# A change to a kernel

A Trainium2 kernel in raw Bass. Each change is traced through the code before it is run; then its result is given, and at the end why.

## The inputs

From the reference program:

~~~python
kernel_name = 'mk_dlrm_tower_d1_rec_r8_b3b5a1'
~~~

The reference program's inputs, by name, type and shape:

~~~text
dense_ctx: float32 [2048, 16]
ids: int32 [2048, 32]
tbl_0: float32 [1250, 16]
tbl_1: float32 [1250, 16]
tbl_2: float32 [1000, 16]
tbl_3: float32 [1000, 16]
tbl_4: float32 [125000, 16]
tbl_5: float32 [1000, 16]
tbl_6: float32 [12500, 16]
tbl_7: float32 [12500, 16]
tbl_8: float32 [12500, 16]
tbl_9: float32 [12500, 16]
tbl_10: float32 [1250, 16]
tbl_11: float32 [12500, 16]
tbl_12: float32 [12500, 16]
tbl_13: float32 [125000, 16]
tbl_14: float32 [125000, 16]
tbl_15: float32 [125000, 16]
tbl_16: float32 [1000, 16]
tbl_17: float32 [125000, 16]
tbl_18: float32 [125000, 16]
tbl_19: float32 [125000, 16]
tbl_20: float32 [125000, 16]
tbl_21: float32 [125000, 16]
tbl_22: float32 [12500, 16]
tbl_23: float32 [125000, 16]
tbl_24: float32 [12500, 16]
tbl_25: float32 [12500, 16]
tbl_26: float32 [1000, 16]
tbl_27: float32 [1000, 16]
tbl_28: float32 [1250, 16]
tbl_29: float32 [12500, 16]
tbl_30: float32 [1250, 16]
tbl_31: float32 [125000, 16]
W_top1: float32 [512, 512]
b_top1: float32 [512]
W_top2: float32 [512, 256]
b_top2: float32 [256]
W_top3: float32 [256, 1]
~~~

## The kernel

This version passes the check below.

~~~python
from collections import namedtuple
from contextlib import ExitStack
import concourse.bass as bass
from concourse import mybir
P = 128
TILES = 2
SLOTS = 2 * TILES
GATHER_ALSO = (3,)
PRODS = 2
ROUND = float(3 * 2 ** 22)
F32 = mybir.dt.float32
BF16 = mybir.dt.bfloat16
F16 = mybir.dt.float16
I32 = mybir.dt.int32
ALU = mybir.AluOpType
ACT = mybir.ActivationFunctionType
AX_X = mybir.AxisListType.X
Kind = namedtuple("Kind", "name fields first rows outer inner number")
def pair_blocks(fields, column):
    sizes = (fields // 2, fields // 4, fields // 8, fields // 8)
    portions, ends = [], []
    for size in sizes:
        first = sum(sizes[:len(portions)])
        blocks = [(0, first, 1, first, size)] if first else []
        width = size // 2
        while width:
            repeats = size // (2 * width)
            if repeats < width:
                for at in range(first, first + size, 2 * width):
                    blocks.append((at, at + width, 1, width, width))
            else:
                for j in range(width):
                    blocks.append((first, first + width + j, repeats, width, 1))
            width //= 2
        portions.append([])
        for lower, upper, repeats, width, height in blocks:
            portions[-1].append((lower, upper, repeats, width, height, column))
            column += repeats * width * height
        ends.append(first + size)
    return portions, ends, column
def free(turn, signals=1):
    return signals * (turn + 1)
def done(turn, signals=1, buffers=1):
    return signals * (turn + 1 + buffers)
def dlrm_tower(nc, kinds, dense, ids, ids_by_half, looked_tables, gathered_tables, consts, w1, b1, w2, b2, w3,
               identity, out):
    B, F = ids.shape
    D = gathered_tables[0].shape[1]
    TERMS = D // 2
    KINDS = len(kinds)
    LOOKED = sum(k.fields for k in kinds)
    N1, N2 = w1.shape[1], w2.shape[1]
    ND = dense.shape[1]
    HALF = P * TILES
    HALVES = B // HALF
    GROUPS = B // (P * SLOTS)
    K1, K2, K3 = w1.shape[0] // P, N1 // P, N2 // P
    portions, ENDS, WIDTH = pair_blocks(F, ND)
    COLUMNS = [blocks[0][-1] for blocks in portions] + [WIDTH]
    PARTS = len(portions) - 1
    LOTS = [[(first, end)] for first, end in zip([0] + ENDS[:-1], ENDS)]
    for n in (1, PARTS):
        first, end = LOTS[n][0]
        LOTS[n] = [(first, (first + end) // 2), ((first + end) // 2, end)]
    WHOLE = COLUMNS[-2] // P
    GATES = [next(n for n in range(1, PARTS + 1) if COLUMNS[n + 1] >= (c + 1) * P) for c in range(WIDTH // P)]
    IOTA = consts.shape[1] - max(k.inner for k in kinds)
    assert WIDTH == w1.shape[0] and K2 == 4 and kinds[-1].outer % 2 == 0
    with ExitStack() as ctx:
        def sb(name, shape, dt=F32):
            return ctx.enter_context(nc.sbuf_tensor(name, shape, dt))
        def psum(name, shape):
            return ctx.enter_context(nc.psum_tensor(name, shape, F32))
        def sem(name):
            return ctx.enter_context(nc.semaphore(name))
        def sems(name, n):
            return [sem(f"{name}{i}") for i in range(n)]
        idx = sb("idx", [P, SLOTS, F - LOOKED + 1], I32)
        idx_looked = sb("idx_looked", [P, B // P, LOOKED], I32)
        emb = sb("emb", [P, SLOTS, F * D])
        dense_sb = sb("dense_sb", [P, B // P, ND])
        prod = sb("prod", [P, D + TERMS, WIDTH])
        zT = sb("zT", [P, K1, HALF])
        h1 = sb("h1", [P, K2, HALF])
        h2 = sb("h2", [P, K3, HALF])
        y = sb("y", [1, HALF])
        w1_sb = sb("w1_sb", [P, K1, N1])
        w2_sb = sb("w2_sb", [P, K2, N2])
        w3_sb = sb("w3_sb", [P, K3])
        b1_sb = sb("b1_sb", [P, K2])
        b2_sb = sb("b2_sb", [P, K3])
        ident = sb("ident", [P, P])
        const = sb("const", [P, consts.shape[1]])
        rows_in = sb("rows_in", [HALVES * LOOKED, HALF], I32)
        scaled_rows = sb("scaled_rows", [HALVES * LOOKED, HALF])
        numbers = sb("numbers", [HALVES * LOOKED, HALF], F16)
        numbers_dram = nc.dram_tensor("numbers_dram", (HALVES * LOOKED, HALF), F16, kind="Internal").ap()
        wide = sb("wide", [P, 2, LOOKED * HALF], F16)
        dist = [sb(f"dist_{k.name}", [P, 2 if k is kinds[-1] else 1, k.fields * HALF], BF16) for k in kinds]
        hot = [sb(f"hot_{k.name}", [P, 2, k.outer, k.fields * HALF], BF16) for k in kinds]
        parts = [sb(f"parts_{k.name}", [P, k.fields * k.outer, 3, k.inner * D], BF16) for k in kinds]
        mask = [sb(f"mask_{k.name}", [P, B // P, k.fields, k.inner], BF16) for k in kinds]
        picked = [sb(f"picked_{k.name}", [P, k.fields * k.inner, D]) for k in kinds]
        block_of = sb("block_of", [P, B // P, LOOKED])
        within = sb("within", [P, B // P, LOOKED])
        prod_flat = prod[:, :, :].rearrange("p d q -> p (d q)")
        raw, at = [], 0
        for k in kinds:
            size = k.fields * k.outer * k.inner * D
            raw.append(prod_flat[0:k.rows, at:at + size].rearrange("p (a c) -> p a c", c=k.inner * D))
            at += size
        tables = []
        for n, k in enumerate(kinds):
            lot = k.fields if k.outer * k.inner < P // 2 else 1
            tables += [(n, slice(f * k.outer, (f + lot) * k.outer)) for f in range(0, k.fields, lot)]
        zT_ps = [psum(f"zT_ps{i}", [P, K1, P]) for i in range(2)]
        mlp_ps = [psum(f"mlp_ps{i}", [P, 512]) for i in range(2)]
        y_ps = psum("y_ps", [1, HALF])
        rows_ps = [psum(f"rows_ps_{k.name}", [P, k.fields * k.inner * D]) for k in kinds]
        last_ps = mlp_ps + rows_ps[0:2]
        weights_loaded = sem("weights_loaded")
        const_loaded = sem("const_loaded")
        ids_loaded = sem("ids_loaded")
        tables_loaded = sems("tables_loaded", len(tables))
        high_made = sem("high_made")
        rest_made = sem("rest_made")
        middle_made = sem("middle_made")
        low_made = sem("low_made")
        blocks_found = sem("blocks_found")
        within_found = sem("within_found")
        masks_made = sem("masks_made")
        zeros_made = sem("zeros_made")
        rows_in_loaded = sem("rows_in_loaded")
        rows_scaled = sem("rows_scaled")
        numbers_made = sem("numbers_made")
        numbers_stored = sem("numbers_stored")
        wide_loaded = sems("wide_loaded", 2)
        dist_made = sems("dist_made", KINDS)
        hot_made = sems("hot_made", KINDS)
        looked_up = sems("looked_up", KINDS)
        masked = sems("masked", KINDS)
        selected = sem("selected")
        idx_loaded = sems("idx_loaded", SLOTS)
        dense_loaded = sem("dense_loaded")
        gather_begun = sem("gather_begun")
        gathered = [{lot: sem(f"gathered{s}_{lot[0]}") for lots in LOTS for lot in lots} for s in range(SLOTS)]
        multiplied = sems("multiplied", SLOTS)
        halved = sem("halved")
        summed = sem("summed")
        whole_summed = sem("whole_summed")
        whole_copied = sem("whole_copied")
        zT_copied = sem("zT_copied")
        h1_made = sem("h1_made")
        h1_relu = sem("h1_relu")
        h2_made = sem("h2_made")
        h2_relu = sem("h2_relu")
        y_made = sem("y_made")
        y_copied = sem("y_copied")
        y_stored = sem("y_stored")
        LAST = KINDS - 1
        SMALL = [(n, a) for n in range(LAST) for a in range(kinds[n].outer)]
        STEPS = (1,) * (K2 + K3) + (2 * len(SMALL) - K2 - K3,)
        block = ctx.enter_context(nc.Block())
        def columns_of(n, q):
            return kinds[n].fields * HALF - (P if n == LAST and TILES * q + 1 in GATHER_ALSO else 0)
        def gathered_from(s):
            return LOOKED - (s in GATHER_ALSO)
        def wide_of(n, q):
            k = kinds[n]
            return wide[0:k.rows, q, k.first * HALF:k.first * HALF + columns_of(n, q)]
        def hot_of(n, q, a):
            return hot[n][0:kinds[n].rows, q, a, 0:columns_of(n, q)]
        def dist_of(n, q, a):
            return dist[n][0:kinds[n].rows, a % 2 if n == LAST else 0, 0:columns_of(n, q)]
        def looked_in(n, s):
            return kinds[n].fields - (n == LAST and s in GATHER_ALSO)
        def terms(s):
            first = D * (s % PRODS)
            return slice(first, first + TERMS)
        def load_wide(sp, q, half):
            numbers_by_half = numbers_dram.rearrange("(h f) n -> h (f n)", f=LOOKED)
            sp.dma_start(wide[:, q, :], numbers_by_half[bass.ds(half, 1), :].to_broadcast([P, LOOKED * HALF])
                         ).then_inc(wide_loaded[q], 16)
        @block.sync
        def _(sp):
            def load_idx(s, row):
                sp.dma_start(idx[:, s, :], ids[bass.ds(row, P), LOOKED - 1:]).then_inc(idx_loaded[s], 16)
            load_idx(0, 0)
            sp.dma_start(rows_in[:, :], ids_by_half).then_inc(rows_in_loaded, 16)
            sp.dma_start(const[:, :], consts).then_inc(const_loaded, 16)
            sp.dma_start(idx_looked[:, :, :], ids.rearrange("(t p) f -> p t f", p=P)[:, :, 0:LOOKED]
                         ).then_inc(ids_loaded, 16)
            for i, (n, lot) in enumerate(tables):
                k = kinds[n]
                if i + 1 == len(tables):
                    sp.wait_ge(numbers_stored, 16)
                    load_wide(sp, 0, 0)
                for p in (slice(0, k.rows // 16 * 16), slice(k.rows // 16 * 16, k.rows)):
                    sp.dma_start(raw[n][p, lot, :], looked_tables[n][p, lot, :]).then_inc(tables_loaded[i], 16)
            load_wide(sp, 1, 1)
            for s in range(1, SLOTS):
                load_idx(s, s * P)
            sp.dma_start(dense_sb[:, :, :], dense.rearrange("(t p) n -> p t n", p=P)).then_inc(dense_loaded, 16)
            for tensor, source in ((ident[:, :], identity), (b1_sb[:, :], b1), (b2_sb[:, :], b2), (w3_sb[:, :], w3),
                                   (w1_sb[:, :, :], w1.rearrange("(c p) n -> p c n", p=P)),
                                   (w2_sb[:, :, :], w2.rearrange("(c p) n -> p c n", p=P))):
                sp.dma_start(tensor, source).then_inc(weights_loaded, 16)
            with sp.Fori(1, GROUPS) as g:
                for s in range(SLOTS):
                    sp.wait_ge(multiplied[s], free(g, PARTS))
                    load_idx(s, (g * SLOTS + s) * P)
                    if s % TILES == 0:
                        load_wide(sp, s // TILES, 2 * g + s // TILES)
        @block.gpsimd
        def _(pool):
            with pool.Fori(0, GROUPS) as g:
                for s in range(SLOTS):
                    pool.wait_ge(multiplied[s], free(g, PARTS))
                    pool.wait_ge(idx_loaded[s], 16 * (g + 1))
                    pool.sem_inc(gather_begun, 1)
                    for f in range(gathered_from(s), F):
                        i = f - (LOOKED - 1)
                        lot = next(lot for lots in LOTS for lot in lots if f < lot[1])
                        nc.gpsimd.indirect_dma_start(
                            emb[:, s, f * D:(f + 1) * D], None, gathered_tables[i],
                            bass.IndirectOffsetOnAxis(ap=idx[:, s, i:i + 1], axis=0)).then_inc(gathered[s][lot], 16)
        @block.scalar
        def _(act):
            def distance(n, g, q, a):
                k = kinds[n]
                act.wait_ge(hot_made[n], k.outer * (2 * g + q) + a + (1 if n == LAST else 2))
                nc.scalar.activation(dist_of(n, q, a), wide_of(n, q), ACT.Abs,
                                     bias=const[0:k.rows, k.number + a:k.number + a + 1]).then_inc(dist_made[n], 1)
            def one_hot(n, g, q, a):
                k = kinds[n]
                act.wait_ge(dist_made[n], k.outer * (2 * g + q) + a + 1)
                nc.scalar.activation(hot_of(n, q, a), dist_of(n, q, a), ACT.Relu,
                                     bias=const[0:k.rows, 0:1], scale=-1.0).then_inc(hot_made[n], 1)
            def last_one_hots(g, q):
                act.wait_ge(wide_loaded[q], 16 * (g + 1))
                act.wait_ge(looked_up[LAST], free(2 * g + q, TILES))
                distance(LAST, g, q, 0)
                for a in range(kinds[LAST].outer):
                    if a + 1 < kinds[LAST].outer:
                        distance(LAST, g, q, a + 1)
                    one_hot(LAST, g, q, a)
            def small_one_hots(gap, ahead):
                if ahead:
                    begin = sum(STEPS[:gap])
                    for i in range(begin, begin + STEPS[gap]):
                        n, a = SMALL[i // 2]
                        (one_hot if i % 2 else distance)(n, *ahead, a)
            def copy_sums(tile, s):
                act.wait_ge(summed, done(tile, 1, PRODS))
                nc.scalar.copy(zT[:, :, (s % TILES) * P:(s % TILES + 1) * P], zT_ps[s % 2][:, :, :]
                               ).then_inc(zT_copied, 1)
            def layers(turn, sample, cols, ahead=None, banks=mlp_ps):
                width = cols.stop - cols.start
                act.wait_ge(h2_made, free(turn, K3))
                if ahead:
                    for n in range(LAST):
                        act.wait_ge(looked_up[n], free(2 * ahead[0] + ahead[1], TILES))
                for m in range(K2):
                    act.wait_ge(h1_made, free(turn, K2) + m + 1)
                    nc.scalar.activation(h1[:, m, cols], banks[m % len(banks)][:, cols], ACT.Relu,
                                         bias=b1_sb[:, m:m + 1]).then_inc(h1_relu, 1)
                    small_one_hots(m, ahead)
                act.wait_ge(y_made, free(turn))
                for m in range(K3):
                    act.wait_ge(h2_made, free(turn, K3) + m + 1)
                    nc.scalar.activation(h2[:, m, cols], mlp_ps[m % 2][:, cols], ACT.Relu,
                                         bias=b2_sb[:, m:m + 1]).then_inc(h2_relu, 1)
                    small_one_hots(K2 + m, ahead)
                act.wait_ge(y_made, done(turn))
                act.wait_ge(y_stored, free(turn, 16))
                nc.scalar.copy(y[:, cols], y_ps[0:1, cols]).then_inc(y_copied, 1)
                small_one_hots(K2 + K3, ahead)
                act.wait_ge(y_copied, done(turn))
                act.dma_start(out[bass.ds(sample, width), :].rearrange("b o -> o b"),
                              y[:, cols]).then_inc(y_stored, 16)
            def half_work(g, q):
                half = 2 * g + q
                act.wait_ge(h1_made, free(half, K2))
                copy_sums(TILES * half, 0)
                last_one_hots(g + 1, q)
                copy_sums(TILES * half + 1, 1)
                layers(half, half * HALF, slice(0, HALF), (g + 1, q))
            def middle(i):
                n, field = tables[i]
                act.wait_ge(rest_made, i + 1)
                nc.scalar.copy(parts[n][0:kinds[n].rows, field, 1, :], raw[n][:, field, :]).then_inc(middle_made, 1)
            for signal, count in ((zT_copied, 2), (h1_relu, K2), (h2_relu, K3), (y_copied, 1), (y_stored, 16),
                                  (dist_made[LAST], kinds[LAST].outer),
                                  *((dist_made[n], 2 * kinds[n].outer) for n in range(LAST))):
                act.sem_inc(signal, count)
            act.wait_ge(numbers_made, 1)
            act.dma_start(numbers_dram, numbers[:, :]).then_inc(numbers_stored, 16)
            for i, (n, field) in enumerate(tables):
                k = kinds[n]
                act.wait_ge(tables_loaded[i], 32)
                nc.scalar.copy(parts[n][0:k.rows, field, 0, :], raw[n][:, field, :]).then_inc(high_made, 1)
                if i:
                    middle(i - 1)
            middle(len(tables) - 1)
            last_one_hots(0, 1)
            act.wait_ge(weights_loaded, 16 * 6)
            with act.Fori(0, GROUPS - 1) as g:
                half_work(g, 0)
                half_work(g, 1)
            for s in range(SLOTS):
                turn, tile, cols = HALVES - 2 + s, SLOTS * (GROUPS - 1) + s, slice(s % TILES * P, (s % TILES + 1) * P)
                act.wait_ge(h1_made, free(turn, K2))
                if s < SLOTS - 1:
                    copy_sums(tile, s)
                    layers(turn, tile * P, cols)
                else:
                    act.wait_ge(whole_summed, 1)
                    nc.scalar.copy(zT[:, 0:WHOLE, cols], zT_ps[s % 2][:, 0:WHOLE, :]).then_inc(whole_copied, 1)
                    act.wait_ge(summed, done(tile, 1, PRODS))
                    nc.scalar.copy(zT[:, WHOLE:, cols], zT_ps[s % 2][:, WHOLE:, :]).then_inc(zT_copied, 1)
                    layers(turn, tile * P, cols, banks=last_ps)
            act.wait_ge(y_stored, free(HALVES - 2 + SLOTS, 16))
        @block.vector
        def _(dve):
            def make_masks():
                for k in kinds:
                    f = slice(k.first, k.first + k.fields)
                    nc.vector.tensor_scalar(within[:, :, f], idx_looked[:, :, f], -(k.inner - 1) / 2, 1.0 / k.inner,
                                            ALU.add, ALU.mult).then_inc(blocks_found, 1)
                dve.wait_ge(blocks_found, KINDS)
                nc.vector.tensor_scalar(block_of[:, :, :], within[:, :, :], ROUND, ROUND,
                                        ALU.add, ALU.subtract).then_inc(blocks_found, 1)
                dve.wait_ge(blocks_found, KINDS + 1)
                for k in kinds:
                    f = slice(k.first, k.first + k.fields)
                    nc.vector.scalar_tensor_tensor(within[:, :, f], block_of[:, :, f], -float(k.inner),
                                                   idx_looked[:, :, f], ALU.mult, ALU.add).then_inc(within_found, 1)
                dve.wait_ge(within_found, KINDS)
                for n, k in enumerate(kinds):
                    shape = [P, B // P, k.fields, k.inner]
                    nc.vector.tensor_tensor(
                        mask[n][:, :, :, :],
                        within[:, :, k.first:k.first + k.fields].unsqueeze(3).to_broadcast(shape),
                        const[:, IOTA:IOTA + k.inner].unsqueeze(1).unsqueeze(1).to_broadcast(shape),
                        ALU.is_equal).then_inc(masks_made, 1)
            def number_blocks():
                c = const[0:HALVES * LOOKED, :]
                nc.vector.tensor_scalar(scaled_rows[:, :], rows_in[:, :], c[:, 1:2], c[:, 2:3],
                                        ALU.mult, ALU.add).then_inc(rows_scaled, 1)
                dve.wait_ge(rows_scaled, 1)
                nc.vector.tensor_scalar(numbers[:, :], scaled_rows[:, :], ROUND, ROUND,
                                        ALU.add, ALU.subtract).then_inc(numbers_made, 1)
            def split_tables():
                for i in range(len(tables) + 1):
                    if i < len(tables):
                        n, lot = tables[i]
                        if i + 1 == len(tables):
                            one_hots(0, range(KINDS))
                        dve.wait_ge(high_made, i + 1)
                        nc.vector.tensor_tensor(raw[n][:, lot, :], raw[n][:, lot, :],
                                                parts[n][0:kinds[n].rows, lot, 0, :],
                                                ALU.subtract).then_inc(rest_made, 1)
                    if i:
                        n, lot = tables[i - 1]
                        dve.wait_ge(middle_made, i)
                        nc.vector.tensor_tensor(parts[n][0:kinds[n].rows, lot, 2, :], raw[n][:, lot, :],
                                                parts[n][0:kinds[n].rows, lot, 1, :],
                                                ALU.subtract).then_inc(low_made, 1)
            def one_hots(q, some):
                dve.wait_ge(wide_loaded[q], 16)
                for n in some:
                    k = kinds[n]
                    for a in range(k.outer):
                        nc.vector.tensor_scalar(hot_of(n, q, a), wide_of(n, q),
                                                const[0:k.rows, k.number + a:k.number + a + 1], 0.0,
                                                ALU.add, ALU.is_equal).then_inc(hot_made[n], 1)
            def select(g, s):
                tile = g * SLOTS + s
                for n, k in enumerate(kinds):
                    count = looked_in(n, s) * k.inner
                    dve.wait_ge(looked_up[n], done(tile, 1, SLOTS))
                    dve.wait_ge(selected, KINDS * tile + n + 1)
                    at_tile = mask[n][:, bass.ds(tile, 1), 0:looked_in(n, s), :].rearrange("p t f a -> p (t f a)")
                    nc.vector.tensor_tensor(
                        picked[n][:, 0:count, :], rows_ps[n][:, 0:count * D].rearrange("p (a d) -> p a d", d=D),
                        at_tile.unsqueeze(2).to_broadcast([P, count, D]), ALU.mult).then_inc(masked[n], 1)
                dve.wait_ge(multiplied[s], free(g, PARTS))
                for n, k in enumerate(kinds):
                    dve.wait_ge(masked[n], done(tile))
                    nc.vector.reduce_sum(
                        fields_of(s, k.first, looked_in(n, s)),
                        picked[n][:, 0:looked_in(n, s) * k.inner, :].rearrange("p (f a) d -> p f d a", a=k.inner),
                        AX_X).then_inc(selected, 1)
            def multiply(s, lower, upper, repeats, width, height, column):
                first = TERMS * (s % PRODS)
                o = prod[:, first:first + D, column:column + repeats * width * height]
                if repeats == 1:
                    shape = [P, height, width, D]
                    low = fields_of(s, lower, width).unsqueeze(1).to_broadcast(shape)
                    high = fields_of(s, upper, height).unsqueeze(2).to_broadcast(shape)
                    o = o.rearrange("p d (j i) -> p j i d", j=height)
                else:
                    span = 2 * width * repeats
                    base = lower // span * span
                    low = fields_of(s, base, span).rearrange("p (r i) d -> p r i d", r=repeats)[:, :, 0:width, :]
                    j = upper - base
                    high = fields_of(s, base, span).rearrange("p (r i) d -> p r i d", r=repeats)[:, :, j:j + 1, :]
                    high = high.to_broadcast([P, repeats, width, D])
                    o = o.rearrange("p d (r i) -> p r i d", r=repeats)
                return nc.vector.tensor_tensor(o, low, high, ALU.mult)
            def fields_of(s, first, count):
                return emb[:, s, first * D:(first + count) * D].rearrange("p (f d) -> p f d", d=D)
            def halve(s, begin, end):
                stay = prod[:, terms(s), begin:end]
                nc.vector.tensor_tensor(stay, stay, prod[:, TERMS:2 * TERMS, begin:end], ALU.add).then_inc(halved, 1)
            def pairs(g, s, split=False):
                tile = g * SLOTS + s
                dve.wait_ge(summed, free(tile))
                at_tile = dense_sb[:, bass.ds(tile, 1), :].rearrange("p t n -> p (t n)")
                nc.vector.tensor_copy(prod[:, terms(s).start, 0:ND], at_tile)
                dve.wait_ge(halved, free(tile, PARTS))
                dve.wait_ge(selected, done(tile, KINDS))
                for n, blocks in enumerate(portions):
                    for i, (first, end) in enumerate(LOTS[n]):
                        dve.wait_ge(gathered[s][first, end], 16 * (end - max(first, gathered_from(s))) * (g + 1))
                        if split and len(LOTS[n]) > 1:
                            lower, upper, repeats, width, height, column = blocks[0]
                            multiply(s, lower, first, repeats, width, end - first, column + (first - upper) * width)
                    for b in blocks[1:] if split and len(LOTS[n]) > 1 else blocks:
                        last = multiply(s, *b)
                    if n:
                        last.then_inc(multiplied[s], 1)
                        dve.wait_ge(multiplied[s], free(g, PARTS) + n)
                        halve(s, COLUMNS[n if n > 1 else 0], COLUMNS[n + 1])
            for signal, count in ((selected, KINDS), (halved, PARTS), *((h, 2) for h in hot_made),
                                  *((m, 1) for m in masked), *((m, PARTS) for m in multiplied)):
                dve.sem_inc(signal, count)
            dve.wait_ge(const_loaded, 16)
            dve.wait_ge(rows_in_loaded, 16)
            number_blocks()
            dve.wait_ge(ids_loaded, 16)
            make_masks()
            dve.wait_ge(masks_made, KINDS)
            split_tables()
            dve.wait_ge(low_made, len(tables))
            one_hots(1, range(LAST))
            for buffer in range(PRODS):
                t = terms(buffer)
                nc.vector.memset(prod[:, t.start + 1:t.stop, 0:ND], 0.0).then_inc(zeros_made, 1)
            dve.wait_ge(zeros_made, PRODS)
            dve.wait_ge(dense_loaded, 16)
            select(0, 0)
            with dve.Fori(0, GROUPS - 1) as g:
                for s in range(SLOTS):
                    pairs(g, s)
                    select(g + (s + 1) // SLOTS, (s + 1) % SLOTS)
            for s in range(SLOTS):
                pairs(GROUPS - 1, s, split=s == SLOTS - 1)
                if s + 1 < SLOTS:
                    select(GROUPS - 1, s + 1)
        @block.tensor
        def _(pe):
            def look_up(g, s, first=False):
                tile = g * SLOTS + s
                half = 2 * g + s // TILES
                for n, k in enumerate(kinds):
                    pe.wait_ge(hot_made[n], k.outer * (half + 1) + 2)
                    pe.wait_ge(masked[n], free(tile))
                    for f in range(looked_in(n, s)):
                        if first:
                            lots = [i for i, (m, lot) in enumerate(tables) if m == n and lot.start <= f * k.outer]
                            pe.wait_ge(low_made, lots[-1] + 1)
                        for a in range(k.outer):
                            for part in range(3):
                                last = nc.tensor.matmul(
                                    rows_ps[n][:, f * k.inner * D:(f + 1) * k.inner * D],
                                    hot[n][0:k.rows, s // TILES, a, bass.ds(f * HALF + s % TILES * P, P)],
                                    parts[n][0:k.rows, f * k.outer + a, part, :],
                                    start=(a == 0 and part == 0), stop=(a == k.outer - 1 and part == 2))
                    last.then_inc(looked_up[n], 1)
            def sum_pairs(g, s, chunks):
                tile = g * SLOTS + s
                pe.wait_ge(zT_copied, free(tile))
                for c in chunks:
                    pe.wait_ge(halved, free(tile, PARTS) + GATES[c])
                    for d in range(TERMS):
                        last = nc.tensor.matmul(
                            zT_ps[s % 2][:, c, :], prod[:, terms(s).start + d, c * P:(c + 1) * P], ident[:, :],
                            start=(d == 0), stop=(d == TERMS - 1), is_transpose=True)
                return last
            def upper_layers(turn, cols, own_banks=False):
                if not own_banks:
                    pe.wait_ge(h1_relu, free(turn, K2) + K2 - 1)
                for m in range(K3):
                    for c in range(K2):
                        if m == 0 and (own_banks or c == K2 - 1):
                            pe.wait_ge(h1_relu, free(turn, K2) + c + 1)
                        last = nc.tensor.matmul(mlp_ps[m % 2][:, cols], w2_sb[:, c, m * P:(m + 1) * P],
                                                h1[:, c, cols], start=(c == 0), stop=(c == K2 - 1))
                    last.then_inc(h2_made, 1)
                pe.wait_ge(y_copied, free(turn))
                for c in range(K3):
                    pe.wait_ge(h2_relu, free(turn, K3) + c + 1)
                    last = nc.tensor.matmul(y_ps[0:1, cols], w3_sb[:, c:c + 1], h2[:, c, cols],
                                            start=(c == 0), stop=(c == K3 - 1))
                last.then_inc(y_made, 1)
            def layers(turn, last_tile, cols):
                pe.wait_ge(zT_copied, done(last_tile, 1, 2))
                for m in range(K2):
                    if m >= 2:
                        pe.wait_ge(h1_relu, free(turn, K2) + m - 1)
                    else:
                        pe.wait_ge(h2_relu, free(turn, K3))
                    for c in range(K1):
                        last = nc.tensor.matmul(mlp_ps[m % 2][:, cols], w1_sb[:, c, m * P:(m + 1) * P],
                                                zT[:, c, cols], start=(c == 0), stop=(c == K1 - 1))
                    last.then_inc(h1_made, 1)
                upper_layers(turn, cols)
            def last_tile(turn, s):
                tile = SLOTS * (GROUPS - 1) + s
                cols = slice(s % TILES * P, (s % TILES + 1) * P)
                def first_layer(chunks, features=range(K2)):
                    for m in features:
                        for c in chunks:
                            last = nc.tensor.matmul(last_ps[m][:, cols], w1_sb[:, c, m * P:(m + 1) * P],
                                                    zT[:, c, cols], start=(c == 0), stop=(c == K1 - 1))
                        if K1 - 1 in chunks:
                            last.then_inc(h1_made, 1)
                sum_pairs(GROUPS - 1, s, range(WHOLE)).then_inc(whole_summed, 1)
                pe.wait_ge(h2_relu, free(turn, K3))
                for n in range(K2 - 2):
                    pe.wait_ge(masked[n], done(tile))
                pe.wait_ge(whole_copied, 1)
                first_layer(range(WHOLE), range(K2 // 2))
                sum_pairs(GROUPS - 1, s, range(WHOLE, K1)).then_inc(summed, 1)
                first_layer(range(WHOLE), range(K2 // 2, K2))
                pe.wait_ge(zT_copied, done(tile, 1, 2))
                first_layer(range(WHOLE, K1))
                upper_layers(turn, cols, own_banks=True)
            for signal, count in ((summed, PRODS), (h1_made, K2), (h2_made, K3), (y_made, 1),
                                  *((n, SLOTS) for n in looked_up)):
                pe.sem_inc(signal, count)
            look_up(0, 0, first=True)
            look_up(0, 1)
            pe.wait_ge(weights_loaded, 16 * 6)
            with pe.Fori(0, GROUPS - 1) as g:
                for s in range(SLOTS):
                    sum_pairs(g, s, range(K1)).then_inc(summed, 1)
                    look_up(g + (s + 2) // SLOTS, (s + 2) % SLOTS)
                    if s % TILES == TILES - 1:
                        layers(2 * g + s // TILES, g * SLOTS + s, slice(0, HALF))
            for s in range(SLOTS - 1):
                sum_pairs(GROUPS - 1, s, range(K1)).then_inc(summed, 1)
                if s + 2 < SLOTS:
                    look_up(GROUPS - 1, s + 2)
                layers(HALVES - 2 + s, SLOTS * (GROUPS - 1) + s, slice(s % TILES * P, (s % TILES + 1) * P))
            last_tile(HALVES - 2 + SLOTS - 1, SLOTS - 1)
LOOK_UP = ((1000, 32, 2), (1250, 32, 2), (12500, 3, 10))
def plan(row_counts):
    kinds, order, column = [], [], 3
    for rows, most, outer in LOOK_UP:
        fields = [f for f, n in enumerate(row_counts) if n == rows][:most]
        partitions = next(p for p in range(P, 0, -1) if rows % (p * outer) == 0)
        kinds.append(Kind(str(rows), len(fields), len(order), partitions, outer, rows // (partitions * outer),
                          column))
        column += outer
        order += fields
    return kinds, order + [f for f in range(len(row_counts)) if f not in order]
def kernel(**inputs):
    import numpy as np
    import concourse.bacc as bacc
    from concourse.bass_utils import run_bass_kernel_spmd
    nc = bacc.Bacc("TRN2", target_bir_lowering=False, num_devices=1)
    arrays = {}
    def dram(name, a):
        a = np.ascontiguousarray(a)
        arrays[name] = a
        return nc.dram_tensor(name, a.shape, mybir.dt.from_np(a.dtype), kind="ExternalInput").ap()
    B, F = inputs["ids"].shape
    kinds, order = plan([inputs[f"tbl_{f}"].shape[0] for f in range(F)])
    looked = sum(k.fields for k in kinds)
    partition = np.arange(P)
    scale, shift = np.zeros(P), np.zeros(P)
    for k in kinds:
        fields = (partition % looked >= k.first) & (partition % looked < k.first + k.fields)
        scale[fields] = 1 / k.inner
        shift[fields] = -(k.inner - 1) / (2 * k.inner)
    columns = [np.ones(P), scale, shift]
    for k in kinds:
        columns += [-(partition * k.outer + a) for a in range(k.outer)]
    columns += [np.full(P, b) for b in range(max(k.inner for k in kinds))]
    consts = np.stack(columns, axis=1).astype(np.float32)
    w1 = np.asarray(inputs["W_top1"])
    nd = inputs["dense_ctx"].shape[1]
    rows = list(range(w1.shape[0] - nd, w1.shape[0]))
    portions, _, _ = pair_blocks(F, nd)
    for lower, upper, repeats, width, height, _ in (b for blocks in portions for b in blocks):
        for at in range(0, 2 * width * repeats, 2 * width):
            for b in range(upper + at, upper + at + height):
                for a in range(lower + at, lower + at + width):
                    i, j = sorted((order[a], order[b]))
                    rows.append(i * F - i * (i + 1) // 2 + j - i - 1)
    def by_partition(v):
        return np.asarray(v).reshape(-1, P).T
    ids = np.asarray(inputs["ids"])[:, order]
    ids_by_half = ids[:, :looked].reshape(-1, P * TILES, looked).transpose(0, 2, 1).reshape(-1, P * TILES)
    looked_tables = [
        dram(f"tables_{k.name}", np.concatenate(
            [np.asarray(inputs[f"tbl_{f}"]).reshape(k.rows, k.outer, -1) for f in order[k.first:k.first + k.fields]],
            axis=1))
        for k in kinds]
    gathered_tables = [dram(f"table_{f}", inputs[f"tbl_{f}"]) for f in order[looked - 1:]]
    out = nc.dram_tensor("out", (B, 1), F32, kind="ExternalOutput").ap()
    dlrm_tower(nc, kinds, dram("dense", inputs["dense_ctx"]), dram("ids", ids), dram("ids_by_half", ids_by_half),
               looked_tables, gathered_tables, dram("consts", consts), dram("w1", w1[rows]),
               dram("b1", by_partition(inputs["b_top1"])), dram("w2", inputs["W_top2"]),
               dram("b2", by_partition(inputs["b_top2"])), dram("w3", by_partition(inputs["W_top3"])),
               dram("identity", np.eye(P, dtype=np.float32)), out)
    return run_bass_kernel_spmd(nc, [arrays], core_ids=[0]).results[0]["out"]
~~~

## The check

Each version is built for the chip and then run in the instruction-level simulator with its race detector on. The run must end, and the outputs must be finite and agree with the reference within bounds. A version can fail by a data race, a semaphore race, a deadlock, NaN or inf, wrong values, a read of memory that it has not written, or a refusal by the build. The simulator fills memory that was never written with NaN and refuses most reads of bytes that still belong to an earlier tile.

## Change 1, to the kernel above

~~~diff
--- before.py
+++ after.py
@@ -83,7 +83,7 @@
         zT = sb("zT", [P, K1, HALF])
         h1 = sb("h1", [P, K2, HALF])
         h2 = sb("h2", [P, K3, HALF])
-        y = sb("y", [1, HALF])
+        y = sb("y", [P, TILES])
         w1_sb = sb("w1_sb", [P, K1, N1])
         w2_sb = sb("w2_sb", [P, K2, N2])
         w3_sb = sb("w3_sb", [P, K3])
@@ -115,7 +115,7 @@
             tables += [(n, slice(f * k.outer, (f + lot) * k.outer)) for f in range(0, k.fields, lot)]
         zT_ps = [psum(f"zT_ps{i}", [P, K1, P]) for i in range(2)]
         mlp_ps = [psum(f"mlp_ps{i}", [P, 512]) for i in range(2)]
-        y_ps = psum("y_ps", [1, HALF])
+        y_ps = psum("y_ps", [P, TILES])
         rows_ps = [psum(f"rows_ps_{k.name}", [P, k.fields * k.inner * D]) for k in kinds]
         last_ps = mlp_ps + rows_ps[0:2]
         weights_loaded = sem("weights_loaded")
@@ -174,6 +174,8 @@
             return dist[n][0:kinds[n].rows, a % 2 if n == LAST else 0, 0:columns_of(n, q)]
         def looked_in(n, s):
             return kinds[n].fields - (n == LAST and s in GATHER_ALSO)
+        def tiles_of(cols):
+            return range(cols.start // P, cols.stop // P)
         def terms(s):
             first = D * (s % PRODS)
             return slice(first, first + TERMS)
@@ -256,6 +258,7 @@
                                ).then_inc(zT_copied, 1)
             def layers(turn, sample, cols, ahead=None, banks=mlp_ps):
                 width = cols.stop - cols.start
+                tiles = slice(cols.start // P, cols.stop // P)
                 act.wait_ge(h2_made, free(turn, K3))
                 if ahead:
                     for n in range(LAST):
@@ -273,11 +276,11 @@
                     small_one_hots(K2 + m, ahead)
                 act.wait_ge(y_made, done(turn))
                 act.wait_ge(y_stored, free(turn, 16))
-                nc.scalar.copy(y[:, cols], y_ps[0:1, cols]).then_inc(y_copied, 1)
+                nc.scalar.copy(y[:, tiles], y_ps[:, tiles]).then_inc(y_copied, 1)
                 small_one_hots(K2 + K3, ahead)
                 act.wait_ge(y_copied, done(turn))
-                act.dma_start(out[bass.ds(sample, width), :].rearrange("b o -> o b"),
-                              y[:, cols]).then_inc(y_stored, 16)
+                act.dma_start(out[bass.ds(sample, width), :].rearrange("(t p) o -> p (t o)", p=P),
+                              y[:, tiles]).then_inc(y_stored, 16)
             def half_work(g, q):
                 half = 2 * g + q
                 act.wait_ge(h1_made, free(half, K2))
@@ -499,10 +502,11 @@
                                                 h1[:, c, cols], start=(c == 0), stop=(c == K2 - 1))
                     last.then_inc(h2_made, 1)
                 pe.wait_ge(y_copied, free(turn))
-                for c in range(K3):
-                    pe.wait_ge(h2_relu, free(turn, K3) + c + 1)
-                    last = nc.tensor.matmul(y_ps[0:1, cols], w3_sb[:, c:c + 1], h2[:, c, cols],
-                                            start=(c == 0), stop=(c == K3 - 1))
+                pe.wait_ge(h2_relu, done(turn, K3))
+                for t in tiles_of(cols):
+                    for c in range(K3):
+                        last = nc.tensor.matmul(y_ps[:, t:t + 1], h2[:, c, t * P:(t + 1) * P], w3_sb[:, c:c + 1],
+                                                start=(c == 0), stop=(c == K3 - 1))
                 last.then_inc(y_made, 1)
             def layers(turn, last_tile, cols):
                 pe.wait_ge(zT_copied, done(last_tile, 1, 2))
~~~

### Trace

1. The hunks, in diff order.
   - `y` goes from `[1, HALF]` to `[P, TILES]`, that is from 1024 bytes to 8 bytes per partition.
   - `y_ps` goes from `[1, HALF]` to `[P, TILES]`, in PSUM.
   - `tiles_of(cols)` is new: a range of tile numbers.
   - ScalarE `layers` gains `tiles = slice(cols.start // P, cols.stop // P)`.
   - The copy becomes `y[:, tiles]` from `y_ps[:, tiles]`, and still signals `y_copied`.
   - The store rearranges `out` as `"(t p) o -> p (t o)"`; it still signals `y_stored`.
   - PE `upper_layers` replaces the wait per `c` by `pe.wait_ge(h2_relu, done(turn, K3))`. The operands are swapped: `h2` is stationary, `w3_sb[:, c:c + 1]` is moving, and there is one group per tile.

2. Matmul shapes. Is each product the same dot product? By the Trainium skill's TensorE page, a matmul computes `lhsT.T @ rhs`. `h2[:, c, t * P:(t + 1) * P]` is `[128, 128]`, features by samples, and `w3_sb[:, c:c + 1]` is `[128, 1]`. The output is `[128, 1]`: row p is the sum over features of chunk c for sample t·128+p. Summing over c gives `y` for that sample, in `y_ps[p, t]`. Both operands are fp32 in SBUF at partition 0, and the output is fp32 in PSUM. `M = 128` and `N = 1` are within the array and one bank. Shapes and values agree.

3. Index ranges. A main-loop turn has `cols = slice(0, 256)`, so `tiles_of` gives 0 and 1 and `tiles` is `slice(0, 2)`. In the tail, s=0 and s=2 have `slice(0, 128)`, giving tile 0; s=1 and s=3 have `slice(128, 256)`, giving tile 1. The h2 slice for t=1 is 128:256, exactly what ScalarE wrote with `h2[:, m, cols]`. No trip reads a column outside the current turn, and `last` is always bound.

4. Accumulation. Does the second tile's start destroy the first tile's result? For t=0 the K3 matmuls run with `start=(c == 0)` and finish their group. Then t=1, c=0 starts in the same bank and quadrants. The skill's PSUM page says this clears the bits of the bank, not the data, and harms only a group that is still open. The t=0 group is finished and gets no more additions, so its sum stays. Later t=1 matmuls touch column 1 only, where the bit was set by their own c=0. Closed by the loop order, `for t` outside and `for c` inside.

5. `h2_relu`. The old last wait was `free(turn, K3) + K3`, which is K3·(turn+1)+K3. The new one is `done(turn, K3)` = K3·(turn+1+1), the same number. At turn 0 the pre-increment is K3 and the target 2·K3; a middle turn 5 waits for 7·K3. Could waiting for all of them up front stop ScalarE? Its relu m needs `h2_made` up to `free(turn, K3) + m + 1`, and PE issued every h2 group before this wait. The `small_one_hots` calls between relus need `looked_up` from earlier look-ups, waited for at the top of `layers`, ScalarE's own `dist_made`, and `hot_made`, which ScalarE raises itself but for VectorE's increments before its main loop. Nothing there needs `y_made` of this turn. No cycle. The first y matmul now waits for the last relu, so every c read is covered.

6. Reuse of `h2`. ScalarE's next turn writes h2 after `act.wait_ge(y_made, free(turn))`, and `y_made` sits on the last matmul over both tiles. PE matmuls complete in program order, as the TensorE page states, so all stationary reads are over too. `w3_sb` is loaded before `pe.wait_ge(weights_loaded, 16 * 6)` passes.

7. Reuse of `y_ps` and `y`. PE waits `pe.wait_ge(y_copied, free(turn))`: 1 at turn 0 from the pre-increment, 2 at turn 1 after the first copy. ScalarE waits `act.wait_ge(y_made, done(turn))`, 2 at turn 0. So in y's bank ScalarE and PE alternate. The copy into `y` follows `y_stored` at `free(turn, 16)`: 16 at turn 0, 32 at turn 1, after the full earlier DMA. In the tail the tile columns alternate, under the same waits. All 128 rows of each copied column were written by matmuls, so no NaN fill is read.

8. PSUM placement. `y_ps` shrinks to 8 bytes; could `rows_ps` now slide into its bank or across a bank edge? The tensors are two zT, two mlp, one y and three rows: eight, as many as the banks. In the old code PE writes `y_ps` with no wait on `masked`, while VectorE's `select` may read `rows_ps[0]`, having waited only for `looked_up`. The old `y_ps` took just 1024 bytes. If allocation were packed, with `mlp_ps` at 2048 bytes each and zT filling whole banks, the first `rows_ps` would have shared y's bank, and this unordered pair would have been a conflict that the check reports. The passing result therefore points to bank-sized placement, under which an 8-byte tensor still takes its own bank. The code does not print the allocator, so a small doubt remains.

9. The copy on ScalarE. `y_ps[:, tiles]` is `[128, 2]` or `[128, 1]` fp32, and `y[:, tiles]` has the same shape; offsets are 0 or 4 bytes, multiples of the element size. Legal.

10. The store. For width 256, `out[...]` is `[256, 1]`; the rearrangement gives p with step 1 and t with step 128, and o has size 1. Partition p, column t goes to `sample + t*128 + p`, which matches step 2. Would merging `(t o)` fail, since t's step is 128 and o's extent is 1? The passing `"p t f a -> p (t f a)"` on a shortened field range for tile 3 already merges a size-1 dim whose step does not match its neighbour, so unit dims are evidently tolerated. That case has the unit dim outside; here it is inside, a slight difference. In the tail, t=1 gives `[128, 1]`.

11. Descriptors. The destination's last dim has step 128, one 4-byte element per descriptor. The DMA page describes this as lowering to one descriptor per element, a matter of speed: 256 elements over 16 engines is about 16 each, far below 65,535. The skill does not say that a builder rejects it; a builder check on strided last dims is a residual risk. The source `y` takes partitions from dim 0 and stays inside its row. The stores of successive turns name disjoint rows of `out`.

12. Weighing. No ordering or value fault appears: semaphore totals are unchanged, and every new read has its producer. The riskiest new access is the two accumulation groups in one bank of `y_ps`, closed by `for t in tiles_of(cols)` enclosing the whole `for c` group. What remains is a possible build refusal of the strided store or of its rearrangement, and less likely a PSUM placement effect. The forecast is that the version passes.

Verdict before the run: it passes the check (chance of passing: 80 in 100).

### Result

The version was refused by the build.

~~~text
ValueError: Your last dimension for out ap.ap=[[1, 128], [128, 2]] isn't contiguous! This results in O(n) DMAs for 1 element each. Fix or silence with `dma_start(..., allow_slow_non_contiguous=True)` or `with nc.allow_non_contiguous_dma(reason=...)`, which add [1, 1] padding
  line 229, in dlrm_tower: @block.scalar
  line 311, in _: half_work(g, 0)
  line 290, in half_work: layers(half, half * HALF, slice(0, HALF), (g + 1, q))
  line 282, in layers: act.dma_start(out[bass.ds(sample, width), :].rearrange("(t p) o -> p (t o)", p=P),
~~~

## Trying a fix

Step 11 found this as a residual risk: in `[[1, 128], [128, 2]]`, belonging to `out`, the last pair steps 128. The repair must make one partition's samples adjacent. Interleaving them in the y matmuls keeps one store per turn, so `y_stored` counts stay; two stores would change them.

~~~diff
--- before.py
+++ after.py
@@ -280,5 +280,5 @@
                 small_one_hots(K2 + K3, ahead)
                 act.wait_ge(y_copied, done(turn))
-                act.dma_start(out[bass.ds(sample, width), :].rearrange("(t p) o -> p (t o)", p=P),
+                act.dma_start(out[bass.ds(sample, width), :].rearrange("(p t) o -> p (t o)", p=P),
                               y[:, tiles]).then_inc(y_stored, 16)
             def half_work(g, q):
@@ -504,7 +504,9 @@
                 pe.wait_ge(y_copied, free(turn))
                 pe.wait_ge(h2_relu, done(turn, K3))
-                for t in tiles_of(cols):
+                tiles = tiles_of(cols)
+                for t in tiles:
                     for c in range(K3):
-                        last = nc.tensor.matmul(y_ps[:, t:t + 1], h2[:, c, t * P:(t + 1) * P], w3_sb[:, c:c + 1],
+                        samples = h2[:, c, cols].rearrange("p (i t) -> p t i", t=len(tiles))[:, t - tiles.start, :]
+                        last = nc.tensor.matmul(y_ps[:, t:t + 1], samples, w3_sb[:, c:c + 1],
                                                 start=(c == 0), stop=(c == K3 - 1))
                 last.then_inc(y_made, 1)
~~~

In a main-loop turn, row p of columns 0 and 1 now holds samples 2p and 2p+1, so `out` becomes `[[2, 128], [1, 2]]`; a tail turn keeps one column of 128 samples. Both tiles read across all of `cols`, each every second sample, covered by the full `h2_relu` wait. The new risk is a refusal of the stationary operand with step 2, or a hidden PSUM fault. Semaphore counts and memory are unchanged, so passing is likely. Chance of passing: 85 in 100.

The patched version passed the check.

The run confirms that the build takes the new store and that outputs and ordering pass; the patched version was not run on a chip. The patch cures the fault for the check: `out` itself is walked contiguously within each partition, without the opt-in. It gives up the unit-step stationary read of `h2` in main-loop turns. One store per tile would be another place to mend, with `y_stored` recounted, so the repair did not have to make one partition's samples adjacent.

## Why change 1 failed

The deciding rule comes from the message: in a raw Bass kernel like this one, a DMA whose last dimension is not contiguous is refused unless the author opts in. The Trainium skill's DMA page gives the cost, one descriptor per element, and advises rearranging so that the last dimension is contiguous. Before the change, `"b o -> o b"` protected the store: its last dimension took a turn's samples with step 1.

On a chip. The build refuses this version, so no program exists and nothing reaches a chip.

The trace in hindsight. Step 11 went wrong in its weighing. It called the pattern "a matter of speed" and left a builder check as a "residual risk". The descriptor count against 65,535 answers a question about hangs, not whether the builder takes the pattern. The printed loads gave a contrast: `"(c p) n -> p c n"` and `"(t p) n -> p t n"` move the partition index outward but keep `n` last and contiguous. The new store had no such dimension, since `o` has size 1. Together with the DMA page's advice to rearrange, that should have lowered the forecast.

Step 10 doubted the merge of `(t o)`, and the message shows that the merge worked. Step 8 inferred bank-sized placement from the earlier pass; no printed line settles that. The swapped operands and per-tile accumulation groups of steps 2 to 4 remain in the patched version, though in a main-loop turn each group now takes every second sample. Step 12 called those groups the riskiest new access. It then closed them and named a refusal of the store as what remained, but still gave that refusal too little weight.

To carry over. When a change alters the access pattern of a DMA, write out the step and count of each side's last dimension after unit dimensions drop out. On a DRAM side like `out`, a last step above 1 with a count above 1 was refused here unless explicitly allowed.
